# A change to a kernel

A Trainium2 kernel in raw Bass for eight cores. Each change is traced through the code before it is run; then its result is given, and at the end why.

## The inputs

From the reference program:

~~~python
kernel_name = 'mk_macaron_d1_jaxref_1024_b41fd2'
def setup_inputs(seed: int = 0):
    np.random.seed(seed)
    _w = jnp.asarray
    def _L0_attn_setup():
        import jax, jax.numpy as jnp
        import numpy as np
        D = 1024
        H = 16
        DH = D // H
        B, N = (4, 1024)
        key = jax.random.key(seed)
        k0, k1, k2 = jax.random.split(key, 3)
        x = jax.random.normal(k0, (B, N, D), jnp.float32)
        Wkqv = jax.random.normal(k1, (H, D, 2 * D + DH), jnp.float32) * 0.02
        bkqv = jnp.zeros((H, 2 * D + DH), jnp.float32)
        Wp = jax.random.normal(k2, (D, D), jnp.float32) * 0.02
        bp = jnp.zeros((D,), jnp.float32)
        return {'x': x, 'Wkqv': Wkqv, 'bkqv': bkqv, 'Wp': Wp, 'bp': bp}
    _L0_attn_in = _L0_attn_setup()
    def _L0_ffn_setup():
        import jax, jax.numpy as jnp
        import numpy as np
        DM = 1024
        NEXPERTS = 32
        EXPERTSETS = 4
        EXPERTSIZE = 32
        BATCH, SEQ = (4, 2048)
        key = jax.random.key(seed)
        k0, k1, k2, k3 = jax.random.split(key, 4)
        scale = 0.02
        x = jax.random.normal(k0, (BATCH, SEQ, DM), jnp.float32)
        controller = jax.random.normal(k1, (DM, NEXPERTS, EXPERTSETS), jnp.float32) * scale
        f1 = jax.random.normal(k2, (DM, NEXPERTS, EXPERTSETS, EXPERTSIZE), jnp.float32) * scale
        bias = jnp.zeros((NEXPERTS, EXPERTSETS, EXPERTSIZE), jnp.float32)
        f2 = jax.random.normal(k3, (NEXPERTS, EXPERTSETS, EXPERTSIZE, DM), jnp.float32) * scale
        return {'x': x, 'controller': controller, 'f1': f1, 'bias': bias, 'f2': f2}
    _L0_ffn_in = _L0_ffn_setup()
    _d = {
        "L0_attn_x": _L0_attn_in["x"],
        "L0_attn_Wkqv": _L0_attn_in["Wkqv"],
        "L0_attn_bkqv": _L0_attn_in["bkqv"],
        "L0_attn_Wp": _L0_attn_in["Wp"],
        "L0_attn_bp": _L0_attn_in["bp"],
        "L0_ffn_controller": _L0_ffn_in["controller"],
        "L0_ffn_f1": _L0_ffn_in["f1"],
        "L0_ffn_bias": _L0_ffn_in["bias"],
        "L0_ffn_f2": _L0_ffn_in["f2"],
    }
    _x0 = _d["L0_attn_x"]
    _d["L0_attn_x"] = jax.random.normal(jax.random.fold_in(jax.random.key(seed), 1), (8, 2048, 1024), dtype=_x0.dtype)
    del _x0
    return _d
~~~

## The kernel

This version passes the check below. Parts that the changes do not touch are left out, as marked.

~~~python
import contextlib
import numpy as np
import ml_dtypes
import concourse.bass as bass
import concourse.mybir as mybir
from concourse.bass_utils import run_bass_kernel_spmd
F32 = mybir.dt.float32
BF16 = mybir.dt.bfloat16
AF = mybir.ActivationFunctionType
ALU = mybir.AluOpType
AX = mybir.AxisListType.X
N_CORE = 8
T = 2048
D = 1024
H = 16
# ... lines 16 to 22 stand in the diff
    return {0: 32 * ti, 1: 128 + 8 * ti, 2: 160 + 24 * ti}[ph] + k
def _host_consts():
# ... lines 25 to 35 left out
def build_program():
    nc = bass.Bass("TRN2", target_bir_lowering=False,
# ... lines 38 to 44 stand in the diff
    f1 = nc.dram_tensor("f1", [D, NESF], F32, kind="ExternalInput").ap()
    fbias_dc = nc.dram_tensor("fbias_c", [128, 32], F32, kind="ExternalInput").ap()
    f2 = nc.dram_tensor("f2", [NESF, D], F32, kind="ExternalInput").ap()
# ... lines 48 to 56 left out
    stk = contextlib.ExitStack()
    with stk:
        def sem(name):
            return stk.enter_context(nc.semaphore(name))
        s_const = sem("s_const")
        s_ctl = sem("s_ctl")
        s_f1 = sem("s_f1")
        s_fb = sem("s_fb")
# ... lines 65 to 83 stand in the diff
        v_hl = sem("v_hl")
        v_t = sem("v_t")
# ... lines 86 to 94 stand in the diff
        a_ap = sem("a_ap")
        a_ap2 = sem("a_ap2")
        a_rl = sem("a_rl")
# ... lines 98 to 121 stand in the diff
                lnfm=sb(st, "lf" + tag, [128, 4096], BF16),
                updf=sb(st, "up" + tag, [128, 4096], BF16),
                f2sl=[sb(st, f"f2{tag}{i}", [128, 2048], BF16) for i in range(3)],
# ... lines 125 to 133 left out
        ln2_fm = sb(rstk, "ln2_fm", [128, 16384], BF16, side="right")
        p1 = contextlib.ExitStack()
        bufa = ffn_bufs(p1, "a")
# ... lines 137 to 149 stand in the diff
        x1t = sb(p3, "x1t", [128, 4096], F32)
        updf3 = sb(p3, "updf3", [128, 4096], BF16)
        p3.close()
# ... lines 153 to 160 left out
        def ffn_sync(e, ph, b, src, dst):
            if ph == 2:
                e.wait_ge(p_t, tgroup(2, 0, 0))
                e.wait_ge(v_t, tgroup(2, 0, 0))
                e.wait_ge(a_pr, 8 * NT)
                e.wait_ge(s_st, 16 * 2 * NT)
# ... lines 167 to 170 left out
            for ti in range(NT):
                if ti > 0:
                    e.wait_ge(s_st, 16 * (tile_no(ph, ti)))
                    if ph == 0:
                        e.wait_ge(a_ap2, ti)
                e.dma_start(b["xt"][:].rearrange("p (s d) -> p s d", s=4),
                            x4(src)[ti]).then_inc(s_x, 16)
                e.wait_ge(v_t, tgroup(ph, ti, 24))
                e.dma_start(x4(dst)[ti], b["xt"][:].rearrange(
                    "p (s d) -> p s d", s=4)).then_inc(s_st, 16)
# ... lines 181 to 211 stand in the diff
                            x4(xs1)[ti]).then_inc(s_x, 16)
                e.wait_ge(v_t, tgroup(1, ti, 8))
                e.dma_start(x4(xs2)[ti], x1t[:].rearrange(
                    "p (s d) -> p s d", s=4)).then_inc(s_st, 16)
            ffn_sync(e, 2, bufb, xs2, out)
            e.wait_ge(s_st, 16 * 3 * NT)
        def ffn_pool(e, ph, b):
            if ph == 2:
                e.wait_ge(p_t, tgroup(2, 0, 0))
                e.wait_ge(v_t, tgroup(2, 0, 0))
                e.wait_ge(s_st, 16 * 2 * NT)
# ... lines 223 to 236 left out
        def pool_program(e):
            ffn_pool(e, 0, bufa)
            e.wait_ge(p_t, tgroup(0, NT, 0))
# ... lines 240 to 256 stand in the diff
        def transpose4(e, g, src):
            if g >= 2:
                e.wait_ge(v_t, g - 1)
            for q in range(4):
                i = e.transpose(psT[:, 1024 * (g % 2) + 128 * q:
                                    1024 * (g % 2) + 128 * (q + 1)],
                                src(q), ident[:])
# ... lines 264 to 270 stand in the diff
                for c in range(8):
                    transpose4(e, tgroup(ph, ti, 2 * c), lambda q: b["updf"][
# ... lines 273 to 279 left out
                    e.wait_ge(v_t, tgroup(ph, ti, 2 * c + 2))
# ... lines 281 to 321 left out
                if ph == 0:
                    e.wait_ge(a_ap2, ti + 1)
# ... lines 324 to 383 stand in the diff
                    if n >= 4:
                        e.wait_ge(a_pr, n - 3)
# ... lines 386 to 405 left out
        def vstep(i):
            i.then_inc(v_own, 1)
            own["v"] += 1
            return own["v"]
        def ln_dve(e, ph, b, ti, second):
# ... lines 411 to 430 left out
            e.tensor_scalar_add(stat[:, 12:16], stat[:, 12:16], 1e-5).then_inc(v_var, 1)
            e.wait_ge(a_inv, n + 1)
            e.scalar_tensor_tensor(stat[:, 24:28], stat[:, 8:12], -1.0, stat[:, 20:24],
                                   ALU.mult, ALU.mult).then_inc(v_nmi, 1)
        def ffn_dve(e, ph, b):
            for ti in range(NT):
                f = fidx(ph, ti)
                if ti > 0 and ph == 0:
                    e.wait_ge(a_ap2, ti)
# ... lines 440 to 442 left out
                if f > 0:
                    e.wait_ge(p_t, tgroup(ph, ti, 0))
                for s in range(4):
# ... lines 446 to 455 stand in the diff
                    e.wait_ge(p_t, g + 1)
                    e.tensor_copy(b["lnfm"][:, 512 * c: 512 * (c + 1)],
                                  psT[:, 1024 * (g % 2): 1024 * (g % 2) + 512]).then_inc(v_t, 1)
                    g += 1
                    e.wait_ge(p_t, g + 1)
                    e.wait_ge(v_t, g)
                    if 8 * f + c > 0:
                        e.wait_ge(p_lg, 8 * f + c)
                    e.tensor_tensor(b["ln32c"][:], b["lnfm"][:, 512 * c: 512 * (c + 1)],
                                    psT[:, 1024 * (g % 2): 1024 * (g % 2) + 512],
                                    ALU.add).then_inc(v_t, 1)
                e.wait_ge(p_lg, 8 * (f + 1))
# ... lines 468 to 480 stand in the diff
                    e.tensor_tensor(b["mh"][:, 512 * j: 512 * (j + 1)],
                                    b["hs"][:, 512 * (j % 2): 512 * (j % 2) + 512],
                                    bank(1 + j % 2), ALU.mult).then_inc(v_mh, 1)
                for s in range(4):
                    for dhh in range(2):
                        g = tgroup(ph, ti, 16 + 2 * s + dhh)
                        xs = b["xt"][:, 1024 * s + 512 * dhh: 1024 * s + 512 * (dhh + 1)]
                        e.wait_ge(p_t, g + 1)
                        e.tensor_tensor(xs, xs, psT[:, 1024 * (g % 2): 1024 * (g % 2) + 512],
                                        ALU.add).then_inc(v_t, 1)
                if ph == 0:
                    ln_dve(e, ph, b, ti, 1)
                    for c in range(8):
                        g = tgroup(ph, ti, 24 + c)
                        e.wait_ge(p_t, g + 1)
                        e.tensor_copy(ln2_fm[:, 2048 * c + 512 * ti: 2048 * c + 512 * ti + 512],
                                      psT[:, 1024 * (g % 2): 1024 * (g % 2) + 512]).then_inc(v_t, 1)
        def attn_dve(e):
# ... lines 499 to 547 stand in the diff
                for s in range(4):
                    for dhh in range(2):
                        g = tgroup(1, ti, 2 * s + dhh)
                        xs = x1t[:, 1024 * s + 512 * dhh: 1024 * s + 512 * (dhh + 1)]
                        e.wait_ge(p_t, g + 1)
# ... lines 553 to 562 stand in the diff
            ffn_dve(e, 2, bufb)
# ... lines 564 to 567 left out
        def ln_act(e, ph, b, ti, second):
# ... lines 569 to 571 left out
            else:
                e.wait_ge(v_t, tgroup(ph, ti, 24))
# ... lines 574 to 580 stand in the diff
                else:
# ... lines 582 to 585 left out
            e.activation(stat[:, 20:24], stat[:, 16:20], AF.Exp, scale=-0.5).then_inc(a_inv, 1)
            e.wait_ge(v_nmi, n + 1)
        def ffn_act(e, ph, b):
            if ph == 2:
                e.wait_ge(v_t, tgroup(2, 0, 0))
            for ti in range(NT):
# ... lines 592 to 596 left out
                for s in range(4):
# ... lines 598 to 604 stand in the diff
                if ti == 0:
                    e.wait_ge(s_fb, 16 * (1 if ph == 0 else 2))
                for j in range(32):
# ... lines 608 to 611 left out
                    e.activation(b["hs"][:, 512 * (j % 2): 512 * (j % 2) + 512],
                                 bank(3 + j % 2), AF.Relu,
                                 bias=b["fb"][:, j: j + 1]).then_inc(a_rl, 1)
# ... lines 615 to 621 left out
                if ph == 0:
                    ln_act(e, ph, b, ti, 1)
                    for s in range(4):
                        i = e.activation(b["updf"][:, 1024 * s: 1024 * (s + 1)],
                                         b["xt"][:, 1024 * s: 1024 * (s + 1)], AF.Identity,
                                         bias=stat[:, 24 + s: 25 + s],
                                         scale=stat[:, 20 + s: 21 + s])
# ... lines 629 to 666 stand in the diff
                    e.wait_ge(p_o, 8 * ti + db + 1)
                    if ti > 0 and db == 0:
                        e.wait_ge(p_t, tgroup(1, ti, 0))
# ... lines 670 to 676 stand in the diff
            ffn_act(e, 2, bufb)
        blk = stk.enter_context(nc.Block())
# ... lines 679 to 684 left out
def kernel(L0_attn_x, L0_attn_Wkqv, L0_attn_bkqv, L0_attn_Wp, L0_attn_bp,
           L0_ffn_controller, L0_ffn_f1, L0_ffn_bias, L0_ffn_f2):
    x = np.ascontiguousarray(np.asarray(L0_attn_x, dtype=np.float32))
    wkqv_a = np.ascontiguousarray(np.asarray(L0_attn_Wkqv, dtype=np.float32))
    bkqv = np.asarray(L0_attn_bkqv, dtype=np.float32)
    wp_a = np.ascontiguousarray(np.asarray(L0_attn_Wp, dtype=np.float32))
    bp = np.asarray(L0_attn_bp, dtype=np.float32)
    ctrl_a = np.ascontiguousarray(
        np.asarray(L0_ffn_controller, dtype=np.float32).reshape(D, 128))
    f1_a = np.ascontiguousarray(
        np.asarray(L0_ffn_f1, dtype=np.float32).reshape(D, NESF))
# ... lines 696 to 712 stand in the diff
    in_maps = [dict(shared, x=np.ascontiguousarray(x[i])) for i in range(N_CORE)]
    res = run_bass_kernel_spmd(nc, in_maps, core_ids=list(range(N_CORE)))
    return np.stack([np.asarray(r["out"], dtype=np.float32) for r in res.results])
~~~

## The check

Each version is built for the chip and then run in the instruction-level simulator with its race detector on. The run must end, and the outputs must be finite and agree with the reference within bounds. A version can fail by a data race, a semaphore race, a deadlock, NaN or inf, wrong values, a read of memory that it has not written, or a refusal by the build. The simulator fills memory that was never written with NaN and refuses most reads of bytes that still belong to an earlier tile. The race detector takes semaphore waits and drains, with what follows from them, as order. Queue order serves between TensorE's matmuls and transposes, except in the row-tile case below; on another engine it does not order a compute instruction's write after an earlier compute instruction's read, whatever the distance. It also counts as data races, when nothing orders them, two engines on one PSUM bank and 32-partition quadrant, reads included; two matmuls from different row tiles of one tiling mode into one bank and quadrant; and two Pool instructions in which different Q7 cores both read or both write the same 16 partitions, the cores being counted from each operand's start partition. A wait on an engine's compute instruction covers its earlier compute instructions. Most reads of SBUF or PSUM bytes last written under another tensor's name are refused, padding included.

## Change 1, to the kernel above

~~~diff
--- before.py
+++ after.py
@@ -16,7 +16,39 @@
 NT = 4
 NESF = 4096
 OF = 2112
-GROUPS = [(0, 512), (512, 512), (1024, 512), (1536, 512), (2048, 64)]
+NSTEP = 16 * H
+ORDER = [3, 15, 0, 14, 1, 13, 2, 12, 4, 11, 5, 10, 6, 9, 7, 8]
+def runs(first, n, longest):
+    out = []
+    for i in range(n):
+        if out and (first + i) % 6 and out[-1][1] < longest:
+            out[-1][1] += 1
+        else:
+            out.append([i, 1])
+    return out
+def banks_of(qb):
+    return (qb + 4) // 4
+def ring_starts():
+    n, pieces = 0, 0
+    m0, q0, v0, s0, sc, ex = [], [], [], [], [], [0]
+    scores = 0
+    for h in range(H):
+        m0.append(n)
+        n += 16
+        q0.append(n)
+        n += 32
+        v0.append(n)
+        n += 16 if h % 2 == 0 else 0
+        for p in range(16):
+            nb = banks_of(ORDER[p])
+            s0.append(n)
+            sc.append(scores)
+            scores += nb
+            pieces += len(runs(n, nb, 2))
+            ex.append(pieces)
+            n += nb
+    return m0, q0, v0, s0, sc, ex
+RM, RQ, RV, RS, SCORES, PIECES = ring_starts()
 def ln_index(ph, ti, second):
     return 2 * ti + second if ph == 0 else 8 + ti
 def tgroup(ph, ti, k):
@@ -38,7 +70,13 @@
                    detect_race_conditions=False)
     x_in = nc.dram_tensor("x", [T, D], F32, kind="ExternalInput").ap()
     wkqv = nc.dram_tensor("wkqv", [H, D, OF], F32, kind="ExternalInput").ap()
-    bkqv_c = nc.dram_tensor("bkqv_c", [128, H * 17], F32, kind="ExternalInput").ap()
+    wqT = nc.dram_tensor("wqT", [H, D, D], F32, kind="ExternalInput").ap()
+    wkT = nc.dram_tensor("wkT", [H, D, D], F32, kind="ExternalInput").ap()
+    wv = nc.dram_tensor("wv", [D, D], F32, kind="ExternalInput").ap()
+    bkqv = nc.dram_tensor("bkqv", [H, OF], F32, kind="ExternalInput").ap()
+    bv_r = nc.dram_tensor("bv_r", [1, D], F32, kind="ExternalInput").ap()
+    bqT = nc.dram_tensor("bqT", [128, 8 * H], F32, kind="ExternalInput").ap()
+    bkT = nc.dram_tensor("bkT", [128, 8 * H], F32, kind="ExternalInput").ap()
     wp = nc.dram_tensor("wp", [D, D], F32, kind="ExternalInput").ap()
     bp_c = nc.dram_tensor("bp_c", [128, 8], F32, kind="ExternalInput").ap()
     ctrl = nc.dram_tensor("ctrl", [D, 128], F32, kind="ExternalInput").ap()
@@ -65,19 +103,26 @@
         s_x = sem("s_x")
         s_f2 = [sem(f"s_f2{i}") for i in range(3)]
         s_st = sem("s_st")
-        s_w = [sem(f"s_w{i}") for i in range(5)]
-        s_vt = sem("s_vt")
-        s_pt = sem("s_pt")
+        s_wqk = sem("s_wqk")
+        s_nat = [sem(f"s_nat{i}") for i in range(4)]
+        s_bq = sem("s_bq")
+        s_bk = sem("s_bk")
+        s_wv = sem("s_wv")
+        s_row = sem("s_row")
+        s_pt = [sem(f"s_pt{i}") for i in range(4)]
+        s_sa = sem("s_sa")
         s_wp = sem("s_wp")
         p_t = sem("p_t")
         p_lg = sem("p_lg")
         p_h = sem("p_h")
         p_f2 = sem("p_f2")
-        p_pj = sem("p_pj")
-        p_sc = sem("p_sc")
+        p_m = sem("p_m")
+        p_q = sem("p_q")
+        p_v = sem("p_v")
+        p_s = sem("p_s")
         p_av = sem("p_av")
+        p_c = sem("p_c")
         p_o = sem("p_o")
-        v_init = sem("v_init")
         v_own = sem("v_own")
         v_var = sem("v_var")
         v_nmi = sem("v_nmi")
@@ -86,9 +131,13 @@
         v_lg = sem("v_lg")
         v_perm = sem("v_perm")
         v_mh = sem("v_mh")
-        v_kv = sem("v_kv")
-        v_mx = sem("v_mx")
-        v_nrm = sem("v_nrm")
+        v_c = sem("v_c")
+        v_m = sem("v_m")
+        v_nat = sem("v_nat")
+        v_wc = sem("v_wc")
+        v_v = sem("v_v")
+        v_nm = sem("v_nm")
+        v_o = sem("v_o")
         a_own = sem("a_own")
         a_sq = sem("a_sq")
         a_inv = sem("a_inv")
@@ -98,24 +147,23 @@
         a_ev = sem("a_ev")
         a_q = sem("a_q")
         a_ex = sem("a_ex")
-        a_o = sem("a_o")
         a_pr = sem("a_pr")
         def sb(st, name, shape, dt, **k):
             return st.enter_context(nc.sbuf_tensor(name, shape, dt, **k))
         ident = sb(stk, "ident", [128, 128], BF16)
         mneg = sb(stk, "mneg", [128, 128], F32)
-        bkqv_sb = sb(stk, "bkqv_sb", [128, H * 17], F32)
-        bkqvq_sb = sb(stk, "bkqvq_sb", [128, H * 17], F32)
         bp_sb = sb(stk, "bp_sb", [128, 8], F32)
-        sqscr = sb(stk, "sqscr", [128, 2048], F32)
         stat = sb(stk, "stat", [128, 32], F32)
-        smx = sb(stk, "smx", [128, 16], F32)
         psF = stk.enter_context(nc.psum_tensor("psF", [128, 3072], F32))
-        psT = stk.enter_context(nc.psum_tensor("psT", [128, 2048], BF16))
+        pst = contextlib.ExitStack()
+        psT = pst.enter_context(nc.psum_tensor("psT", [128, 2048], BF16))
+        pst.close()
+        psO = stk.enter_context(nc.psum_tensor("psO", [128, 1024], F32))
         def bank(b, w=512, off=0):
             return psF[:, 512 * b + off: 512 * b + off + w]
         def ffn_bufs(st, tag):
             return dict(
+                sq=sb(st, "sq" + tag, [128, 2048], F32),
                 f1=sb(st, "f1" + tag, [128, 32768], BF16),
                 mh=sb(st, "mh" + tag, [128, 16384], BF16),
                 xt=sb(st, "xt" + tag, [128, 4096], F32),
@@ -137,13 +185,30 @@
         p1.close()
         sa = sb(rstk, "sa", [128, 16384], BF16, side="right")
         p2 = contextlib.ExitStack()
-        Qb = sb(p2, "Qb", [128, 16384], BF16)
-        Kb = sb(p2, "Kb", [128, 16384], BF16)
-        Vfm = sb(p2, "Vfm", [128, 2048], BF16)
-        Vtm = sb(p2, "Vtm", [128, 2048], BF16)
-        Pst = [sb(p2, f"Pst{i}", [128, 2048], BF16) for i in range(2)]
-        PTs = sb(p2, "PTs", [128, 2048], BF16)
-        wsl = [sb(p2, f"wsl{i}", [128, 4096], BF16) for i in range(5)]
+        wq_sb = sb(p2, "wq_sb", [128, 8192], BF16)
+        wk_sb = sb(p2, "wk_sb", [128, 8192], BF16)
+        M_sb = sb(p2, "M_sb", [128, 8192], BF16)
+        Q_sb = sb(p2, "Q_sb", [128, 16384], BF16)
+        V_sb = sb(p2, "V_sb", [128, 2048], BF16)
+        wv_sb = sb(p2, "wv_sb", [128, 8 * 130], BF16)
+        stg = sb(p2, "stg", [128, 2048], BF16)
+        P_sb = [sb(p2, f"P_sb{i}", [128, 2048 if i % 2 else 1024], BF16) for i in range(4)]
+        PT_sb = [sb(p2, f"PT_sb{i}", [128, 2048 if i % 2 else 1024], BF16) for i in range(4)]
+        nat = [sb(p2, f"nat{i}", [128, 1024], BF16) for i in range(4)]
+        bq_row = sb(p2, "bq_row", [128, 1024], F32)
+        bk_row = sb(p2, "bk_row", [128, 1024], F32)
+        bv_row = sb(p2, "bv_row", [128, 1024], F32)
+        bqT_sb = sb(p2, "bqT_sb", [128, 8 * H], F32)
+        bkT_sb = sb(p2, "bkT_sb", [128, 8 * H], F32)
+        ones = sb(p2, "ones", [128, 128], F32)
+        c_sb = sb(p2, "c_sb", [128, H], F32)
+        u_sb = sb(p2, "u_sb", [128, 16], F32)
+        w_sb = sb(p2, "w_sb", [128, 16], F32)
+        t_sb = sb(p2, "t_sb", [128, 32], F32)
+        mxv = sb(p2, "mxv", [128, 16], F32)
+        nmx = sb(p2, "nmx", [128, 8], F32)
+        smx = sb(p2, "smx", [128, 16], F32)
+        lsum = sb(p2, "lsum", [128, 8], F32)
         p2.close()
         p3 = contextlib.ExitStack()
         wp_sb = sb(p3, "wp_sb", [128, 8192], BF16)
@@ -181,31 +246,31 @@
         def sync_program(e):
             e.dma_start(ident[:], c_ident).then_inc(s_const, 16)
             e.dma_start(mneg[:], c_mneg).then_inc(s_const, 16)
-            e.dma_start(bkqv_sb[:], bkqv_c).then_inc(s_const, 16)
             e.dma_start(bp_sb[:], bp_c).then_inc(s_const, 16)
             ffn_sync(e, 0, bufa, x_in, xs1)
-            for h in range(H):
-                e.wait_ge(v_kv, 36 * (h + 1))
-                if h > 0:
-                    e.wait_ge(p_av, 16 * h)
-                    e.wait_ge(s_pt, 16 * 16 * h)
+            e.wait_ge(p_t, tgroup(0, NT, 0))
+            e.wait_ge(v_t, tgroup(0, NT, 0))
+            e.wait_ge(a_ap2, NT)
+            e.wait_ge(s_st, 16 * NT)
+            e.dma_start(bv_row[:], bv_r[0, :].partition_broadcast(128)).then_inc(s_row, 16)
+            e.dma_start(bqT_sb[:], bqT).then_inc(s_row, 16)
+            e.dma_start(bkT_sb[:], bkT).then_inc(s_row, 16)
+            for k in range(NSTEP):
+                n = ORDER[k % 16] + 1
+                e.wait_ge(a_ex, PIECES[k + 1])
+                if k >= 4:
+                    e.wait_ge(p_av, k - 3)
                 e.dma_start_transpose(
-                    Vtm[:].rearrange("p (i q) -> p i q", i=16),
-                    Vfm[:].rearrange("p (i k) -> p i k", i=16)).then_inc(s_vt, 16)
-                for qb in range(16):
-                    n = qb + 1
-                    k = 16 * h + qb
-                    e.wait_ge(v_nrm, k + 1)
-                    if k > 0:
-                        e.wait_ge(p_av, k)
-                        e.wait_ge(s_pt, 16 * k)
-                    e.wait_ge(s_vt, 16 * (h + 1))
+                    PT_sb[k % 4][:, 0: 128 * n].rearrange("p (i q) -> p i q", i=n),
+                    P_sb[k % 4][:, 0: 128 * n].rearrange("p (i k) -> p i k", i=n)
+                ).then_inc(s_pt[k % 4], 16)
+                if k % 32 == 31:
+                    hp = k // 32
+                    e.wait_ge(v_o, k + 1)
                     e.dma_start_transpose(
-                        PTs[:, 0: 128 * n].rearrange("p (i q) -> p i q", i=n),
-                        Pst[qb % 2][:, 0: 128 * n].rearrange(
-                            "p (i k) -> p i k", i=n)).then_inc(s_pt, 16)
-            e.wait_ge(p_av, 16 * H)
-            e.wait_ge(a_o, 16 * H)
+                        sa[:, 2048 * hp: 2048 * (hp + 1)].rearrange("p (i q) -> p i q", i=16),
+                        stg[:].rearrange("p (i k) -> p i k", i=16)).then_inc(s_sa, 16)
+            e.wait_ge(s_sa, 16 * 8)
             for ti in range(NT):
                 e.wait_ge(s_st, 16 * tile_no(1, ti))
                 e.dma_start(x1t[:].rearrange("p (s d) -> p s d", s=4),
@@ -240,17 +305,54 @@
             e.wait_ge(v_t, tgroup(0, NT, 0))
             e.wait_ge(a_ap2, NT)
             e.wait_ge(s_st, 16 * NT)
+            nn = 0
+            def natural(col, h):
+                nonlocal nn
+                for c in range(8):
+                    if nn >= 4:
+                        e.wait_ge(v_nat, nn - 3)
+                    e.dma_start(nat[nn % 4][:], wkqv[h, 128 * c: 128 * (c + 1),
+                                                     col: col + 1024]).then_inc(s_nat[nn % 4], 16)
+                    nn += 1
+            def head_weights(h):
+                if h > 0:
+                    e.wait_ge(p_m, 16 * h)
+                e.dma_start(wq_sb[:].rearrange("p (c i) -> p c i", c=8),
+                            wqT[h].rearrange("(c p) i -> p c i", p=128)).then_inc(s_wqk, 16)
+                e.dma_start(wk_sb[:].rearrange("p (c i) -> p c i", c=8),
+                            wkT[h].rearrange("(c p) i -> p c i", p=128)).then_inc(s_wqk, 16)
+            def value_weights(g):
+                if g > 0:
+                    e.wait_ge(p_v, 16 * g)
+                e.dma_start(wv_sb[:].rearrange("p (c n) -> p c n", c=8)[:, :, 0:128],
+                            wv.rearrange("(c p) n -> p c n", p=128)[
+                                :, :, 128 * g: 128 * (g + 1)]).then_inc(s_wv, 16)
+            def key_row(h):
+                if h > 0:
+                    e.wait_ge(v_nat, nn)
+                e.dma_start(bk_row[:], bkqv[h, 0:1024].partition_broadcast(128)
+                            ).then_inc(s_bk, 16)
+            head_weights(0)
+            e.dma_start(bq_row[:], bkqv[0, 1024:2048].partition_broadcast(128)).then_inc(s_bq, 16)
+            natural(0, 0)
+            for h in range(2):
+                key_row(h)
+                natural(1024, h)
+            value_weights(0)
             for h in range(H):
-                for g in range(5):
-                    g0, gw = GROUPS[g]
-                    if h > 0:
-                        e.wait_ge(p_pj, 68 * (h - 1) + (16 * (g + 1) if g < 4 else 68))
-                        e.wait_ge(s_w[g], 16 * h)
-                    e.dma_start(wsl[g][:, 0:8 * gw].rearrange("p (c e) -> p c e", c=8),
-                                wkqv[h].rearrange("(c p) e -> p c e", p=128)[
-                                    :, :, g0:g0 + gw]).then_inc(s_w[g], 16)
-            e.wait_ge(p_av, 16 * H)
-            e.wait_ge(a_o, 16 * H)
+                if h + 1 < H:
+                    e.wait_ge(v_nat, nn)
+                    e.dma_start(bq_row[:], bkqv[h + 1, 1024:2048].partition_broadcast(128)
+                                ).then_inc(s_bq, 16)
+                    natural(0, h + 1)
+                if h + 2 < H:
+                    key_row(h + 2)
+                    natural(1024, h + 2)
+                if h % 2 == 1 and h + 1 < H:
+                    value_weights((h + 1) // 2)
+                if h + 1 < H:
+                    head_weights(h + 1)
+            e.wait_ge(s_sa, 16 * 8)
             e.dma_start(wp_sb[:].rearrange("p (c d) -> p c d", c=8),
                         wp.rearrange("(c p) d -> p c d", p=128)).then_inc(s_wp, 16)
             ffn_pool(e, 2, bufb)
@@ -264,7 +366,7 @@
             i.then_inc(p_t, 1)
         def ffn_pe(e, ph, b):
             f = fidx(ph, 0)
-            e.wait_ge(s_const, 64)
+            e.wait_ge(s_const, 48)
             for ti in range(NT):
                 f = fidx(ph, ti)
                 e.wait_ge(v_hl, 4 * (f + 1))
@@ -324,60 +426,103 @@
                     for c in range(8):
                         transpose4(e, tgroup(ph, ti, 24 + c), lambda q: b["updf"][
                             :, 1024 * q + 128 * c: 1024 * q + 128 * (c + 1)])
-        SET = [[0, 1, 2, 3], [3, 4, 5, 0]]
+        def ring_release(n):
+            h = max(i for i in range(H) if RM[i] <= n)
+            if n < RQ[h]:
+                return v_m, 16 * h + n - RM[h] + 1
+            if n < RV[h]:
+                return a_q, 32 * h + n - RQ[h] + 1
+            if n < RS[16 * h]:
+                return v_v, 16 * (h // 2) + n - RV[h] + 1
+            k = max(i for i in range(16 * h, 16 * h + 16) if RS[i] <= n)
+            r = runs(RS[k], banks_of(ORDER[k % 16]), 2)
+            piece = max(i for i in range(len(r)) if r[i][0] <= n - RS[k])
+            return a_ex, PIECES[k] + piece + 1
         def attn_pe(e):
+            def take(n):
+                if n >= 6:
+                    e.wait_ge(*ring_release(n - 6))
+                return n % 6
+            def values(k):
+                n = ORDER[k % 16] + 1
+                c0 = 64 * ((k // 16) % 2)
+                e.wait_ge(s_pt[k % 4], 16 * (k // 4 + 1))
+                if k >= 2:
+                    e.wait_ge(v_o, k - 1)
+                for i2 in range(n):
+                    i = e.matmul(psO[:, 512 * (k % 2): 512 * (k % 2) + 64],
+                                 PT_sb[k % 4][:, 128 * i2: 128 * (i2 + 1)],
+                                 V_sb[:, 128 * i2 + c0: 128 * i2 + c0 + 64],
+                                 start=(i2 == 0), stop=(i2 == n - 1))
+                i.then_inc(p_av, 1)
             e.wait_ge(v_t, tgroup(0, NT, 0))
             e.wait_ge(a_ev, 2 * NT)
+            e.wait_ge(v_c, 1)
+            for c in range(8):
+                i = e.matmul(psO[:, 0:H], ones[:], bqT_sb[:, H * c: H * (c + 1)],
+                             start=(c == 0), stop=(c == 7))
+            i.then_inc(p_c, 1)
+            e.wait_ge(v_c, 2)
             for h in range(H):
-                for j in range(17):
-                    g, jj = min(j // 4, 4), j % 4
-                    gw = GROUPS[g][1]
-                    m = 128 if j < 16 else 64
-                    for ts in range(4):
-                        if ts == 0 and jj == 0:
-                            e.wait_ge(s_w[g], 16 * (h + 1))
-                        if j == 0 and h > 0:
-                            e.wait_ge(a_o, 16 * h)
-                        elif 0 < j <= 8:
-                            e.wait_ge(v_kv, 36 * h + 4 * (j - 1) + ts + 1)
-                        elif j > 8:
-                            e.wait_ge(a_q, 32 * h + 4 * (j - 9) + ts + 1)
+                e.wait_ge(s_wqk, 32 * (h + 1))
+                for ib in range(8):
+                    for jh in range(2):
+                        b = take(RM[h] + 2 * ib + jh)
                         for c in range(8):
-                            i = e.matmul(
-                                psF[0:m, 512 * ts: 512 * ts + 512],
-                                wsl[g][:, gw * c + 128 * jj: gw * c + 128 * jj + m],
-                                ln2_fm[:, 2048 * c + 512 * ts: 2048 * c + 512 * (ts + 1)],
-                                start=(c == 0), stop=(c == 7))
-                        i.then_inc(p_pj, 1)
-                e.wait_ge(v_kv, 36 * (h + 1))
-                e.wait_ge(a_q, 32 * (h + 1))
-                for qb in range(16):
-                    k = 16 * h + qb
-                    st = SET[qb % 2]
-                    W = 128 * (qb + 1)
-                    nb = (W + 511) // 512
-                    if k > 1:
-                        e.wait_ge(a_o, k - 1)
-                    for c in range(8):
-                        for i2 in range(nb):
-                            kw = min(512, W - 512 * i2)
-                            i = e.matmul(
-                                bank(st[i2], kw),
-                                Qb[:, 2048 * c + 128 * qb: 2048 * c + 128 * (qb + 1)],
-                                Kb[:, 2048 * c + 512 * i2: 2048 * c + 512 * i2 + kw],
-                                start=(c == 0), stop=(c == 7))
-                    i.then_inc(p_sc, 1)
-                    e.wait_ge(s_pt, 16 * (k + 1))
-                    for i2 in range(qb + 1):
-                        i = e.matmul(
-                            psF[0:64, 512 * st[1]: 512 * st[1] + 128],
-                            Vtm[:, 128 * i2: 128 * i2 + 64],
-                            PTs[:, 128 * i2: 128 * (i2 + 1)],
-                            start=(i2 == 0), stop=(i2 == qb))
-                    i.then_inc(p_av, 1)
+                            i = e.matmul(bank(b),
+                                         wq_sb[:, 1024 * c + 128 * ib: 1024 * c + 128 * (ib + 1)],
+                                         wk_sb[:, 1024 * c + 512 * jh: 1024 * c + 512 * (jh + 1)],
+                                         start=(c == 0), stop=(c == 7))
+                        i.then_inc(p_m, 1)
+                    if h > 0 and 1 <= ib <= 3:
+                        values(16 * h - 4 + ib)
+                for ts in range(4):
+                    for jb in range(8):
+                        if ts == 0:
+                            e.wait_ge(v_m, 16 * h + (15 if jb < 4 else 16))
+                        b = take(RQ[h] + 8 * ts + jb)
+                        for c in range(8):
+                            i = e.matmul(bank(b),
+                                         M_sb[:, 1024 * c + 128 * jb: 1024 * c + 128 * (jb + 1)],
+                                         ln2_fm[:, 2048 * c + 512 * ts: 2048 * c + 512 * (ts + 1)],
+                                         start=(c == 0), stop=(c == 7))
+                        i.then_inc(p_q, 1)
+                if h % 2 == 0:
+                    e.wait_ge(v_wc, h // 2 + 1)
+                    e.wait_ge(s_wv, 16 * (h // 2 + 1))
+                    for tb in range(16):
+                        b = take(RV[h] + tb)
+                        for c in range(8):
+                            i = e.matmul(bank(b, 130),
+                                         ln2_fm[:, 2048 * c + 128 * tb: 2048 * c + 128 * (tb + 1)],
+                                         wv_sb[:, 130 * c: 130 * (c + 1)],
+                                         start=(c == 0), stop=(c == 7))
+                        i.then_inc(p_v, 1)
+                for p in range(16):
+                    k = 16 * h + p
+                    qb = ORDER[p]
+                    if p == 0:
+                        e.wait_ge(a_q, 32 * h + 8)
+                    elif p == 1:
+                        e.wait_ge(a_q, 32 * (h + 1))
+                    for i2 in range(banks_of(qb)):
+                        kw = min(512, 128 * (qb + 1) - 512 * i2)
+                        b = take(RS[k] + i2)
+                        for c in range(8):
+                            i = e.matmul(bank(b, kw),
+                                         Q_sb[:, 2048 * c + 128 * qb: 2048 * c + 128 * (qb + 1)],
+                                         ln2_fm[:, 2048 * c + 512 * i2: 2048 * c + 512 * i2 + kw],
+                                         start=(c == 0), stop=(c == 7))
+                        i.then_inc(p_s, 1)
+                    if p >= 3:
+                        if p == 3 and h % 2 == 0:
+                            e.wait_ge(v_v, 16 * (h // 2 + 1))
+                        values(k - 3)
+            for k in range(NSTEP - 3, NSTEP):
+                values(k)
         def proj_pe(e):
             e.wait_ge(s_wp, 16)
-            e.wait_ge(a_o, 16 * H)
+            e.wait_ge(s_sa, 16 * 8)
             for ti in range(NT):
                 for db in range(8):
                     n = 8 * ti + db
@@ -446,10 +591,10 @@
                     half = (s % 2) * 1024
                     up = b["updf"][:, 1024 * s: 1024 * (s + 1)]
                     e.wait_ge(a_ap, 4 * f + s + 1)
-                    w = vstep(e.tensor_copy(up, sqscr[:, half: half + 1024]))
+                    w = vstep(e.tensor_copy(up, b["sq"][:, half: half + 1024]))
                     e.wait_ge(v_own, w)
                     e.tensor_tensor(b["mh"][:, 1024 * s: 1024 * (s + 1)],
-                                    sqscr[:, half: half + 1024], up,
+                                    b["sq"][:, half: half + 1024], up,
                                     ALU.subtract).then_inc(v_hl, 1)
                 for c in range(8):
                     g = tgroup(ph, ti, 2 * c)
@@ -468,13 +613,13 @@
                 e.wait_ge(s_ctl, 48 * (1 if ph == 0 else 2))
                 w = vstep(e.tensor_tensor(b["lg"][:], bank(0), b["tie"][:], ALU.add))
                 e.wait_ge(v_own, w)
-                w = vstep(e.reduce_max(sqscr[:, 0:16].rearrange("p (g o) -> p g o", o=1),
+                w = vstep(e.reduce_max(b["sq"][:, 0:16].rearrange("p (g o) -> p g o", o=1),
                                        b["lg"][:].rearrange("p (g t) -> p g t", g=16), AX))
                 e.wait_ge(v_own, w)
                 for g in range(16):
                     i = e.tensor_single_scalar(b["perm"][:, 32 * g: 32 * (g + 1)],
                                                b["lg"][:, 32 * g: 32 * (g + 1)],
-                                               sqscr[:, g: g + 1], ALU.is_equal)
+                                               b["sq"][:, g: g + 1], ALU.is_equal)
                 i.then_inc(v_perm, 1)
                 for j in range(32):
                     e.wait_ge(a_rl, 32 * f + j + 1)
@@ -499,49 +644,103 @@
             e.wait_ge(p_t, tgroup(0, NT, 0))
             e.wait_ge(a_ap2, NT)
             e.wait_ge(s_st, 16 * NT)
-            zero = vstep(e.memset(Vfm[64:128, :], 0.0))
-            e.wait_ge(v_own, zero)
+            w = vstep(e.memset(ones[:], 1.0))
+            e.wait_ge(s_row, 48)
+            e.wait_ge(v_own, w)
+            e.scalar_tensor_tensor(bqT_sb[:], bqT_sb[:], 1.0 / 32.0, bkT_sb[:],
+                                   ALU.mult, ALU.mult).then_inc(v_c, 1)
+            nn = 0
+            def natural(row, to):
+                nonlocal nn
+                for c in range(8):
+                    e.wait_ge(s_nat[nn % 4], 16 * (nn // 4 + 1))
+                    e.scalar_tensor_tensor(nat[nn % 4][:], nat[nn % 4][:], 1.0 / 32.0, row[:],
+                                           ALU.mult, ALU.mult,
+                                           accum_out=to[:, c: c + 1]).then_inc(v_nat, 1)
+                    nn += 1
+            def query_bias(h):
+                e.wait_ge(s_bq, 16 * (h + 1))
+                natural(bq_row, u_sb[:, 8 * (h % 2): 8 * (h % 2) + 8])
+            def key_bias(h):
+                e.wait_ge(s_bk, 16 * (h + 1))
+                natural(bk_row, w_sb[:, 8 * (h % 2): 8 * (h % 2) + 8])
+            def output(k):
+                qb, h = ORDER[k % 16], k // 16
+                np_ = PIECES[k + 1] - PIECES[k]
+                if k % 32 == 0 and k > 0:
+                    e.wait_ge(s_sa, 16 * (k // 32))
+                w = vstep(e.reduce_sum(lsum[:, k % 4: k % 4 + 1],
+                                       smx[:, 4 * (k % 4): 4 * (k % 4) + np_], AX))
+                e.wait_ge(v_own, w)
+                w = vstep(e.reciprocal(lsum[:, 4 + k % 4: 5 + k % 4], lsum[:, k % 4: k % 4 + 1]))
+                e.wait_ge(p_av, k + 1)
+                e.wait_ge(v_own, w)
+                e.tensor_scalar_mul(stg[:, 128 * qb + 64 * (h % 2): 128 * qb + 64 * (h % 2) + 64],
+                                    psO[:, 512 * (k % 2): 512 * (k % 2) + 64],
+                                    lsum[:, 4 + k % 4: 5 + k % 4]).then_inc(v_o, 1)
+            e.wait_ge(p_c, 1)
+            e.tensor_copy(c_sb[:], psO[:, 0:H]).then_inc(v_c, 1)
+            query_bias(0)
+            key_bias(0)
+            key_bias(1)
             for h in range(H):
-                for j in range(8):
-                    for ts in range(4):
-                        e.wait_ge(p_pj, 68 * h + 4 * j + ts + 1)
-                        e.tensor_scalar_add(
-                            Kb[:, 2048 * j + 512 * ts: 2048 * j + 512 * (ts + 1)], bank(ts),
-                            bkqv_sb[:, 17 * h + j: 17 * h + j + 1]).then_inc(v_kv, 1)
-                if h > 0:
-                    e.wait_ge(s_vt, 16 * h)
-                for ts in range(4):
-                    e.wait_ge(p_pj, 68 * h + 64 + ts + 1)
-                    e.tensor_scalar_add(
-                        Vfm[0:64, 512 * ts: 512 * (ts + 1)],
-                        psF[0:64, 512 * ts: 512 * ts + 512],
-                        bkqv_sb[0:64, 17 * h + 16: 17 * h + 17]).then_inc(v_kv, 1)
-                for qb in range(16):
-                    k = 16 * h + qb
-                    par = qb % 2
-                    st = SET[par]
-                    W = 128 * (qb + 1)
-                    nb = (W + 511) // 512
-                    db, off = st[nb - 1], W - 512 * (nb - 1) - 128
-                    e.wait_ge(p_sc, k + 1)
-                    w = vstep(e.tensor_tensor(bank(db, 128, off), bank(db, 128, off),
+                for ib in range(8):
+                    for jh in range(2):
+                        n = 2 * ib + jh
+                        e.wait_ge(p_m, 16 * h + n + 1)
+                        e.tensor_copy(M_sb[:, 1024 * ib + 512 * jh: 1024 * ib + 512 * (jh + 1)],
+                                      bank((RM[h] + n) % 6)).then_inc(v_m, 1)
+                    if h > 0 and 1 <= ib <= 3:
+                        output(16 * h - 4 + ib)
+                if h % 2 == 0:
+                    e.wait_ge(v_nat, nn)
+                    e.tensor_copy(wv_sb[:].rearrange("p (c n) -> p n c", c=8)[:, 128:130, :],
+                                  w_sb[:].rearrange("p (n c) -> p n c", n=2)).then_inc(v_wc, 1)
+                if h + 1 < H:
+                    query_bias(h + 1)
+                if h + 2 < H:
+                    e.wait_ge(v_wc, h // 2 + 1)
+                    key_bias(h + 2)
+                if h % 2 == 0:
+                    for tb in range(16):
+                        b = (RV[h] + tb) % 6
+                        e.wait_ge(p_v, 16 * (h // 2) + tb + 1)
+                        e.tensor_tensor(t_sb[:, 2 * tb: 2 * tb + 2], bank(b, 2, 128),
+                                        c_sb[:, h: h + 2], ALU.add)
+                        e.tensor_tensor(V_sb[:, 128 * tb: 128 * (tb + 1)], bank(b, 128),
+                                        bv_row[:, 64 * h: 64 * h + 128], ALU.add).then_inc(v_v, 1)
+                    e.wait_ge(v_v, 16 * (h // 2 + 1))
+                for p in range(16):
+                    k = 16 * h + p
+                    qb = ORDER[p]
+                    nb = banks_of(qb)
+                    kw = 128 * (qb + 1) - 512 * (nb - 1)
+                    m0 = 8 * (k % 2)
+                    nv = 0
+                    if nb > 1:
+                        e.wait_ge(p_s, SCORES[k] + nb - 1)
+                    for i0, n in runs(RS[k], nb - 1, 8):
+                        b = (RS[k] + i0) % 6
+                        vstep(e.reduce_max(mxv[:, m0 + nv: m0 + nv + 1], bank(b, 512 * n), AX))
+                        nv += 1
+                    b = (RS[k] + nb - 1) % 6
+                    e.wait_ge(p_s, SCORES[k] + nb)
+                    w = vstep(e.tensor_tensor(bank(b, 128, kw - 128), bank(b, 128, kw - 128),
                                               mneg[:], ALU.add))
                     e.wait_ge(v_own, w)
-                    for i2 in range(nb):
-                        w = vstep(e.reduce_max(stat[:, 20 + i2: 21 + i2],
-                                               bank(st[i2], min(512, W - 512 * i2)), AX))
+                    w = vstep(e.reduce_max(mxv[:, m0 + nv: m0 + nv + 1], bank(b, kw), AX))
+                    nv += 1
                     e.wait_ge(v_own, w)
-                    e.reduce_max(stat[:, 26 + par: 27 + par], stat[:, 20: 20 + nb], AX,
-                                 negate=True).then_inc(v_mx, 1)
-                    e.wait_ge(a_ex, k + 1)
-                    w = vstep(e.reduce_sum(smx[:, 8 + 2 * par: 9 + 2 * par],
-                                           smx[:, 4 * par: 4 * par + nb], AX))
+                    w = vstep(e.reduce_max(nmx[:, k % 4: k % 4 + 1], mxv[:, m0: m0 + nv], AX,
+                                           negate=True))
+                    t = t_sb[:, 2 * qb + h % 2: 2 * qb + h % 2 + 1]
                     e.wait_ge(v_own, w)
-                    w = vstep(e.reciprocal(smx[:, 12 + 2 * par: 14 + 2 * par],
-                                           smx[:, 8 + 2 * par: 10 + 2 * par]))
-                    e.wait_ge(v_own, w)
-                    e.tensor_scalar_mul(Pst[par][:, 0:W], Pst[par][:, 0:W],
-                                        smx[:, 12 + 2 * par: 13 + 2 * par]).then_inc(v_nrm, 1)
+                    e.scalar_tensor_tensor(nmx[:, 4 + k % 4: 5 + k % 4], nmx[:, k % 4: k % 4 + 1],
+                                           t, t, ALU.subtract, ALU.add).then_inc(v_nm, 1)
+                    if p >= 3:
+                        output(k - 3)
+            for k in range(NSTEP - 3, NSTEP):
+                output(k)
         def proj_dve(e):
             for ti in range(NT):
                 e.wait_ge(s_x, 16 * (tile_no(1, ti) + 1))
@@ -553,10 +752,7 @@
                         e.tensor_tensor(xs, xs, psT[:, 1024 * (g % 2): 1024 * (g % 2) + 512],
                                         ALU.add).then_inc(v_t, 1)
         def dve_program(e):
-            e.wait_ge(s_const, 64)
-            e.tensor_scalar_mul(bkqvq_sb[:], bkqv_sb[:], 1.0 / 32.0).then_inc(v_init, 1)
-            e.memset(smx[:], 1.0).then_inc(v_init, 1)
-            e.wait_ge(v_init, 2)
+            e.wait_ge(s_const, 48)
             ffn_dve(e, 0, bufa)
             attn_dve(e)
             proj_dve(e)
@@ -574,7 +770,7 @@
             if n > 0:
                 e.wait_ge(v_nmi, n)
             for s in range(4):
-                i = e.activation(sqscr[:, 0:1024], b["xt"][:, 1024 * s: 1024 * (s + 1)],
+                i = e.activation(b["sq"][:, 0:1024], b["xt"][:, 1024 * s: 1024 * (s + 1)],
                                  AF.Square, accum_out=stat[:, 4 + s:5 + s])
                 if s < 3:
                     e.wait_ge(a_own, astep(i))
@@ -598,7 +794,7 @@
                     if 4 * f + s >= 2:
                         e.wait_ge(v_hl, 4 * f + s - 1)
                     half = (s % 2) * 1024
-                    e.activation(sqscr[:, half: half + 1024],
+                    e.activation(b["sq"][:, half: half + 1024],
                                  b["xt"][:, 1024 * s: 1024 * (s + 1)], AF.Identity,
                                  bias=stat[:, 24 + s: 25 + s],
                                  scale=stat[:, 20 + s: 21 + s]).then_inc(a_ap, 1)
@@ -629,38 +825,32 @@
                     i.then_inc(a_ap2, 1)
         def attn_act(e):
             e.wait_ge(v_t, tgroup(0, NT, 0))
-            e.wait_ge(v_init, 2)
             for h in range(H):
-                for j in range(8):
-                    for ts in range(4):
-                        e.wait_ge(p_pj, 68 * h + 32 + 4 * j + ts + 1)
-                        e.activation(
-                            Qb[:, 2048 * j + 512 * ts: 2048 * j + 512 * (ts + 1)],
-                            bank(ts), AF.Identity,
-                            bias=bkqvq_sb[:, 17 * h + 8 + j: 17 * h + 9 + j],
-                            scale=1.0 / 32.0).then_inc(a_q, 1)
-                for qb in range(16):
-                    k = 16 * h + qb
-                    par = qb % 2
-                    st = SET[par]
+                e.wait_ge(v_nat, 8 if h == 0 else 16 * h + 16)
+                for n in range(32):
+                    ts, jb = n // 8, n % 8
+                    e.wait_ge(p_q, 32 * h + n + 1)
+                    e.activation(
+                        Q_sb[:, 2048 * jb + 512 * ts: 2048 * jb + 512 * (ts + 1)],
+                        bank((RQ[h] + n) % 6), AF.Identity,
+                        bias=u_sb[:, 8 * (h % 2) + jb: 8 * (h % 2) + jb + 1],
+                        scale=1.0 / 32.0).then_inc(a_q, 1)
+                for p in range(16):
+                    k = 16 * h + p
+                    qb = ORDER[p]
                     W = 128 * (qb + 1)
-                    nb = (W + 511) // 512
-                    e.wait_ge(v_mx, k + 1)
-                    if k >= 2:
-                        e.wait_ge(s_pt, 16 * (k - 1))
-                    for i2 in range(nb):
-                        kw = min(512, W - 512 * i2)
-                        i = e.activation(Pst[par][:, 512 * i2: 512 * i2 + kw],
-                                         bank(st[i2], kw), AF.Exp,
-                                         bias=stat[:, 26 + par: 27 + par],
-                                         accum_out=smx[:, 4 * par + i2: 4 * par + i2 + 1])
-                    i.then_inc(a_ex, 1)
-                    e.wait_ge(p_av, k + 1)
-                    ro = 64 * (h % 2)
-                    e.activation(
-                        sa[ro:ro + 64, 2048 * (h // 2) + 128 * qb:
-                           2048 * (h // 2) + 128 * (qb + 1)],
-                        psF[0:64, 512 * st[1]: 512 * st[1] + 128], AF.Copy).then_inc(a_o, 1)
+                    nb = banks_of(qb)
+                    e.wait_ge(v_nm, k + 1)
+                    if k >= 4:
+                        e.wait_ge(s_pt[k % 4], 16 * (k // 4))
+                    for x, (i0, n) in enumerate(runs(RS[k], nb, 2)):
+                        c0 = 512 * i0
+                        c1 = min(W, 512 * (i0 + n))
+                        e.activation(P_sb[k % 4][:, c0: c1],
+                                     bank((RS[k] + i0) % 6, c1 - c0), AF.Exp,
+                                     bias=nmx[:, 4 + k % 4: 5 + k % 4],
+                                     accum_out=smx[:, 4 * (k % 4) + x: 4 * (k % 4) + x + 1]
+                                     ).then_inc(a_ex, 1)
         def proj_act(e):
             for ti in range(NT):
                 for db in range(8):
@@ -670,7 +860,7 @@
                     e.activation(updf3[:, 512 * db: 512 * (db + 1)], bank(db % 4),
                                  AF.Identity, bias=bp_sb[:, db: db + 1]).then_inc(a_pr, 1)
         def act_program(e):
-            e.wait_ge(s_const, 64)
+            e.wait_ge(s_const, 48)
             ffn_act(e, 0, bufa)
             attn_act(e)
             proj_act(e)
@@ -696,17 +886,22 @@
     fb = np.asarray(L0_ffn_bias, dtype=np.float32).reshape(NESF)
     f2_a = np.ascontiguousarray(
         np.asarray(L0_ffn_f2, dtype=np.float32).reshape(NESF, D))
-    bkqv_c = np.zeros((128, H * 17), dtype=np.float32)
-    for h in range(H):
-        for j in range(16):
-            bkqv_c[:, 17 * h + j] = bkqv[h, 128 * j: 128 * (j + 1)]
-        bkqv_c[0:64, 17 * h + 16] = bkqv[h, 2048:2112]
+    wqT = np.ascontiguousarray(wkqv_a[:, :, D:2 * D].transpose(0, 2, 1))
+    wkT = np.ascontiguousarray(wkqv_a[:, :, 0:D].transpose(0, 2, 1))
+    wv = np.ascontiguousarray(wkqv_a[:, :, 2 * D:].transpose(1, 0, 2)).reshape(D, D)
+    bkqv = np.ascontiguousarray(bkqv)
+    bv_r = np.ascontiguousarray(bkqv[:, 2 * D:]).reshape(1, D)
+    bqT = np.ascontiguousarray(
+        bkqv[:, D:2 * D].reshape(H, 8, 128).transpose(2, 1, 0)).reshape(128, 8 * H)
+    bkT = np.ascontiguousarray(
+        bkqv[:, 0:D].reshape(H, 8, 128).transpose(2, 1, 0)).reshape(128, 8 * H)
     bp_c = np.ascontiguousarray(bp.reshape(8, 128).T)
     fbias_c = np.ascontiguousarray(fb.reshape(32, 128).T)
     ident, mneg, tie_tile, E = _host_consts()
     nc = build_program()
     shared = {
-        "wkqv": wkqv_a, "bkqv_c": bkqv_c, "wp": wp_a, "bp_c": bp_c,
+        "wkqv": wkqv_a, "wqT": wqT, "wkT": wkT, "wv": wv, "bkqv": bkqv,
+        "bv_r": bv_r, "bqT": bqT, "bkT": bkT, "wp": wp_a, "bp_c": bp_c,
         "ctrl": ctrl_a, "f1": f1_a, "fbias_c": fbias_c, "f2": f2_a,
         "c_ident": ident, "c_mneg": mneg, "c_tie": tie_tile, "c_E": E,
     }
~~~

### Trace

1. Hunks in order.
 - Helpers: `GROUPS` goes. `NSTEP`=256, `ORDER`, `runs`, `banks_of`, `ring_starts` arrive; they number uses of a six-bank ring in psF.
 - DRAM: transposed Q/K weights, joined V weights, bias rows.
 - Semaphores renamed per new stage (p_m, p_q, p_v, p_s, v_m, v_v, v_nm, v_o, s_pt[4], s_sa).
 - PSUM: psT is closed and psO (2 banks) takes its bytes. sqscr becomes `b["sq"]`.
 - p2: new tiles wq/wk/M/Q/V/stg/P/PT/nat and small ones.
 - Sync, Pool, PE, DVE and ACT attention programs are rewritten; host arrays follow; s_const 64 becomes 48.

2. Space. p2: three 16384 tiles (49152), Q 32768, V 4096, wv 2080, stg 4096, P 12288, PT 12288, nat 8192, rows 12288, two bias tables 1024, ones 512, small tiles 512, total 139296 B. With ln2_fm and sa (65536) and the constants (928) this is 205760 B, against about 208 KiB: about 7 KiB free. PSUM: 6+2 banks. It fits.

3. Does P_sb hold each step? Even slots have 1024 columns. Even positions of ORDER are 3,0,1,2,4,5,6,7, so n ≤ 8 and 128·8=1024. Odd positions go to n=16, 2048 columns. Closed.

4. psO over psT. PE waits `v_t, tgroup(0, NT, 0)` before its first psO write, so DVE's psT reads are finished. Later psT transposes rewrite their 512 columns before DVE reads them. c uses psO bank 0, and PE waits `v_c, 2` before `values` can touch it. `values(k)` waits v_o ≥ k-1, so output k-2 has left that bank.

5. Arithmetic. M[i,j]=Σe Wq[i,e]Wk[j,e]; Q' is M applied to ln2, scaled by 1/32, with u = Wk·bq/32. Scores against ln2 then miss only a term constant per query row, which softmax cancels. The `subtract, add` of t in nmx leaves the shift unchanged apart from rounding. Values agree.

6. v_nat counts. DVE: query 0 →8, keys 0,1 →24, loop 0 →40, with query 1 ending at 32. ACT waits 16h+16: h=1 gives 32, h=2 gives 48, h=15 gives 256 after query 15 (248+8). Pool issues nat tiles in the same order, with slot reuse gated by `nn - 3`. Weights for head h are issued at the end of Pool loop h-1, whose waits need only head h-1's M, so no cycle shows.

7. Ring release. `take(n)` waits for the release of n-6. Score banks are released by a_ex, which follows v_nm, so DVE has left the bank as well. M is released by v_m, Q by a_q, V by v_v. Odd heads have RV=RS, so the V branch is skipped. Bank conflicts are excluded by these lines.

8. wv_sb: Pool writes columns 0:128 of each 130 while DVE writes 128:130; the bytes are disjoint. DVE's later overwrite comes after its p_v waits. M_sb: Q with jb<4 needs n=14, which is v_m 15, as coded. Q_sb: p=0 is qb 3, inside ts 0, a_q 32h+8.

9. `output(k)` on DVE. Its first instruction is `reduce_sum(lsum..., smx[:, 4 * (k % 4): ... + np_])`. smx is written by ACT's Exp through `accum_out`, with `.then_inc(a_ex, 1)`. DVE has no wait on a_ex; `e.wait_ge(p_av, k + 1)` stands after the reduce_sum. Is the read ordered by another route?

10. Inside a head, output(k-3) runs after DVE waited p_s for all of step k. PE's last take there waited for the release of RS[k]+nb-7. Covering step k-3's last bank RS[k-2]-1 needs nb(k-2)+nb(k-1)+nb(k) ≥ 6. The nb sequence is 1,4,1,4,1,4,1,4,2,3,2,3,2,3,2,3. Triples are at least 1+4+1=6, so all pass, with equality at p=4 reaching exactly the last bank. Ordered.

11. Between heads, output(16h-3) follows p_m for n=3, whose take waited for the release of RM-3. Step 16h-3 ends at RM-6. ib=2 waits RM-1 against RM-4; ib=3 waits past RM-1. Ordered.

12. The tail: `for k in range(NSTEP - 3, NSTEP): output(k)` has no new ring use before it. A head pair uses 104+88=192 numbers, so the ring ends at 1536. RS[255]=1533, RS[254]=1531, RS[253]=1528. The last take is 1535, which waited for the release of 1529. That is step 253, bank offset 1. With first=1528 (mod 6 = 4), runs are banks 4,5 and then 0: two pieces, and offset 1 lies in the first. The second piece of step 253 is not covered.

13. Other edges at that point: output(252) waited p_av 253; values(252) waited s_pt for step 252, whose transpose waited a_ex only through PIECES[253]. So output(253) reads smx column 5 with no order after ACT's second Exp piece of step 253. Output(254) is plainer: before its reduce_sum DVE has p_av 254, hence a_ex up to PIECES[254], while step 254's Exp increments come after that. Output(255) repeats it one step on. v_o and v_own are DVE's own; s_sa is waited only at k%32==0. No edge closes it.

14. Remaining places: smx slot reuse is ordered by v_nm (ACT's step k follows output(k-4)). lsum 4+k%4 reuse follows p_av, through v_o ≥ k-3. stg reuse waits s_sa. PT reuse waits p_av k-3. P_sb reuse waits s_pt.

15. Weighing: build, space, values and progress look sound up to the end of attention. The last three outputs read smx with no wait that covers the writing Exp. The Exp probably finishes in time, but between two engines the detector counts only semaphore waits and drains, with what follows from them, and this gap exists on every schedule. The forecast is a data race on smx between ACT and DVE.

Verdict before the run: it fails with a data race (chance of passing: 6 in 100).

### Result

The version failed with a data race.

~~~text
RaceCondition: Single-core race (core 0)
READ(smx) without proper synchronization with prior op WRITE(smx) which is Activation instruction #1165, but this READ is only synchronized with Activation instructions through #1164.
Prior Instruction I-34879 : ACT Activation out=[dt.bfloat16@P_sb1_set+1024:[[2048, 128], [1, 256]], dt.float32@smx_set+5:[[16, 128], [1, 1]]] in=[dt.float32@psF_set:[[3072, 128], [1, 256]], dt.float32@nmx_set+5:[[8, 128], [1, 1]], 1, 0] func=ActivationFunctionType.Exp  update:S[a_ex]++1
Current Instruction I-31503 : DVE TensorReduce out=[dt.float32@lsum_set+1:[[8, 128], [1, 1]]] in=[dt.float32@smx_set+4:[[16, 128], [1, 2]]] op=AluOpType.add axis=AxisListType.X  update:S[v_own]++1
~~~

## Trying a fix

Steps 9, 12 and 13 already found this: P_sb1 from column 1024 with 256 columns and smx column 5 identify step 253's second Exp piece, Activation #1165, while output(253) is ordered only through #1164. One wait in `output` also covers steps 254 and 255.

~~~diff
--- before.py
+++ after.py
@@ -668,4 +668,5 @@
                 qb, h = ORDER[k % 16], k // 16
                 np_ = PIECES[k + 1] - PIECES[k]
+                e.wait_ge(a_ex, PIECES[k + 1])
                 if k % 32 == 0 and k > 0:
                     e.wait_ge(s_sa, 16 * (k // 32))
~~~

`PIECES[k + 1]` counts every Exp piece through step k, so each `reduce_sum` follows all its smx writes, in the tail too. No cycle is added: ACT needs only v_nm k+1, issued before `output(k)`, and the later p_av wait already depends on the same count through the transpose. Later a_ex increments follow the counted ones. What remains is a fault hidden behind this race, in the projection handover or the values; the waits printed there look complete. Chance of passing: 88 in 100.

The patched version passed the check.

The run confirms that the added wait cures the race for all steps; it was not run on a chip. The wait gives up no part of the change. Moving the existing p_av wait above `reduce_sum` would also serve. "ACT needs only v_nm k+1" is false: from `k >= 4` ACT also has `e.wait_ge(s_pt[k % 4], 16 * (k // 4))`, for step k-4, whose transpose does not depend on `output(k)`, so no cycle follows.

## Why change 1 failed

The deciding rule is the check's own: only semaphore waits and drains, with what follows from them, order two engines. Before the change, `e.wait_ge(a_ex, k + 1)` stood directly before DVE's `reduce_sum` and protected it. The rewrite dropped that wait and left the order to the ring. The Trainium skill's architecture page likewise calls unsynchronised access by independent engines a real hazard; a late Exp would give a wrong softmax denominator.

The trace in hindsight. The forecast of a data race on `smx` was right. Steps 12 and 13 decided it; their ring numbers recount as written, and steps 10 and 11 hold too.

Step 6 is false where it says Pool loop h-1's "waits need only head h-1's M". `value_weights` also has `e.wait_ge(p_v, 16 * g)`, and the loop waits on `v_nat`. That `p_v` belongs to head h-2's values, earlier on PE, so the conclusion of no cycle survives.

Step 15's "probably finishes in time" is a guess that no run tested. The patched version's pass settles, for the simulator, the doubts over space, values, progress and the other edges.

To carry over. When a cross-engine read has no wait of its own and leans on buffer-ring back-pressure, check the drained tail after the loop, where no later ring use supplies the order, down to each piece of a split write.
